# A change to a kernel

A Trainium2 kernel in raw Bass. Each change is traced through the code before it is run; then its result is given, and at the end why.

## The inputs

The reference program's inputs, by name, type and shape:

~~~text
L0_attn_x: float32 [4, 2048, 256]
L0_attn_w_qkv: float32 [768, 256]
L0_attn_w_out: float32 [256, 256]
L0_ffn_w_router: float32 [8, 256]
L0_ffn_w_gate: float32 [512, 256]
L0_ffn_w_down: float32 [8, 256, 512]
L0_c: float32 [4, 256]
L0_wmod: float32 [256, 1536]
~~~

## The kernel

This version passes the check below. Parts that the changes do not touch are left out, as marked.

~~~python
from contextlib import ExitStack
import concourse.bass as bass
from concourse import mybir
F32 = mybir.dt.float32
BF16 = mybir.dt.bfloat16
F32R = mybir.dt.float32r
I32 = mybir.dt.int32
ALU = mybir.AluOpType
ACT = mybir.ActivationFunctionType
AX_X = mybir.AxisListType.X
P = 128
D = 256
DC = D // P
# ... lines 14 to 19 left out
BATCH = 4
SEQ = 2048
TOK = BATCH * SEQ
TILES = TOK // P
GT = 4
GROUPS = TILES // GT
GW = GT * P
TPB = SEQ // P
E = 8
F = 512
FC = F // P
CAP = 1280
SLOTS = E * CAP
ROW = D + 4 + D
BW = 256
BS = CAP // BW
# ... lines 36 to 38 left out
NR = 29
def adaln_block(nc, x, wqkv, wo, wr, wg, wd, c, wmod, out, xe, mod_rows):
    with ExitStack() as ctx:
# ... lines 42 to 48 left out
        QT = sb("QT", [P, 2, DC, GW])
        QM = sb("QM", [P, 2, 2, DC, P])
        KT = sb("KT", [P, 2, DC, GW])
        VA = sb("VA", [P, 2, GT, H, SW])
        hT = sb("hT", [P, 2, DC, GW], F32R)
        N1 = sb("N1", [P, GT, D])
        N2 = sb("N2", [P, GT, D])
        Hrow = sb("Hrow", [P, 2, GT, ROW])
# ... lines 57 to 72 left out
        saca2 = sb("saca2", [P, 2 * DC])
        MB = sb("MB", [P, BATCH, 3, D])
        ident = sb("ident", [P, P])
        tri = sb("tri", [P, 2, P])
        before = sb("before", [P, P], BF16)
# ... lines 78 to 102 left out
        lg = sb("lg", [P, GT, E])
        pos = sb("pos", [P, GT, E])
# ... lines 105 to 116 left out
        pick = sb("pick", [P, 2, GT, E])
        slot = sb("slot", [P, 2, GT])
        sloti = sb("sloti", [P, 2, 2, GT], I32)
# ... lines 120 to 157 left out
        PJ = [ps("PJ0"), ps("PJ1")]
        SCW = ctx.enter_context(nc.psum_tensor("SCW", [P, 4, 512], F32))
        SC = [SCW[:, k, :] for k in range(2)]
        KR, MA = SCW[:, 2, :], SCW[:, 3, :]
# ... lines 162 to 164 left out
        lg_ps = PJ[1][:, P:2 * P].rearrange("p (t w) -> p t w", t=GT)
        pos_ps = PJ[1][:, 0:GT * E].rearrange("p (t e) -> p t e", t=GT)
# ... lines 167 to 180 left out
        gb_in = [sem("gb_in0"), sem("gb_in1")]
        mb_in = sem("mb_in")
# ... lines 183 to 190 left out
        pj_read = sem("pj_read")
# ... lines 192 to 194 left out
        h_raw = sem("h_raw")
# ... lines 196 to 200 left out
        knt_full = sem("knt_full")
        kn_done = sem("kn_done")
        state_full = sem("state_full")
# ... lines 204 to 206 left out
        on_full = sem("on_full")
# ... lines 208 to 220 left out
        n2_ready = sem("n2_ready")
        last_rows = sem("last_rows")
        h2_scaled = sem("h2_scaled")
        h2_done = sem("h2_done")
        h2t_full = sem("h2t_full")
        h2t_done = sem("h2t_done")
        wr_zero = sem("wr_zero")
        lgt_full = sem("lgt_full")
        lgt_done = sem("lgt_done")
        lg_full = sem("lg_full")
        taken = sem("taken")
        route = sem("route")
        gexp = sem("gexp")
        numbered = sem("numbered")
        col2_full = sem("col2_full")
        col2_done = sem("col2_done")
        pos_full = sem("pos_full")
        breath = sem("breath")
        rested = sem("rested")
        sent = [sem("sent0"), sem("sent1")]
# ... lines 241 to 258 left out
        def at_least(eng, s, n):
            if not (isinstance(n, int) and n <= 0):
                eng.wait_ge(s, n)
        def run_slots(slot, early=None):
            for n in range(-8, TILES + 10):
                slot(n // 8, n % 8, n)
                if early and n < 8:
# ... lines 266 to 271 stand in the diff
            return (it - back) // 2 if isinstance(it, int) else (it - back) // 2
        def headslot(r):
            return [2 * r, 2 * r + 1]
        @block.sync
        def _(sp):
# ... lines 277 to 282 left out
            for dst, src in ((w_o[:], wo), (w_r[:, :, 0:E], wr), (w_g_raw, wg)):
                sp.dma_start(dst, src).then_inc(w_in, 16)
            sp.wait_ge(gate_fix, 5)
            sp.dma_start(mod_rows, mod12.rearrange("p k d -> p (k d)")).then_inc(mb_in, 16)
# ... lines 287 to 289 left out
            sp.wait_ge(mb_in, 16)
            sp.dma_start(MB[:].rearrange("p b k d -> p b (k d)"),
                         mod_rows[:, 0:3 * D].unsqueeze(0).to_broadcast([P, BATCH, 3 * D])).then_inc(mb_in, 16)
# ... lines 293 to 298 left out
            def leave(i, k):
                g = i * 2 + k
                sp.wait_ge(x1_done, g * GT + GT)
                sp.dma_start(out[bass.ds(g * GW, GW), :].rearrange("(t p) d -> p t d", p=P),
                             X[:, bass.ds(g * GT, GT), :]).then_inc(stored, 16)
                at_least(sp, sent[k], i * 128)
                sp.dma_start(Hrow[:, k, :, D + 4:ROW],
                             mod_rows[bass.ds(i // 2, 1), 3 * D:4 * D].unsqueeze(1).to_broadcast([P, GT, D])
                             ).then_inc(gb_in[k], 16)
# ... lines 308 to 313 left out
            def load_wd(ep, k, n):
# ... lines 315 to 317 left out
                sp.dma_start(WD_raw[k].rearrange("p f n -> p (f n)"),
                             wd[bass.ds((ep * 2 + k) * P, P), :]).then_inc(wd_in[k], 16)
            sp.wait_ge(last_rows, 1)
            sp.wait_ge(h2t_done, 2 * GROUPS)
            load_wd(0, 0, 0)
            for k in range(2):
                sp.wait_ge(sent[k], 128 * (GROUPS // 2))
            sp.wait_ge(av_done, TILES)
            sp.wait_ge(route, NR * GROUPS)
            def load_rows(ep, s, n):
                S = ep * (2 * BS) + s
                if n >= BS:
                    sp.wait_ge(ys_done, 2 * (S - BS) + 2)
# ... lines 331 to 342 left out
        def _(pool):
            pool.memset(w_r[:], 0.0).then_inc(wr_zero, 1)
            pool.memset(erow[:], 0.0).then_inc(fills, 1)
            pool.memset(ident[:], 1.0).then_inc(fills, 1)
# ... lines 347 to 375 left out
            def breather(k):
                pool.tensor_tensor(idle[:, k:k + 1], mhalf[:, 0:1], mhalf[:, 0:1], ALU.add).then_inc(breath, 1)
            def slot_(it, j, n):
                T = it * 8 + j
# ... lines 380 to 395 stand in the diff
                def modulate():
                    hp = 1 - gp
                    if gn == 1 and q == 2:
                        pool.wait_ge(mb_in, 32)
                    b = halves(it, 0 if gp == 1 else 1)
                    if gn >= 3 and q == 2:
                        pool.wait_ge(sent[hp], 128 * ((it - 1) if gp == 0 else it))
                    if q == 2:
                        number(gn - 1)
                    pool.wait_ge(n2_ready, 4 * (G - 1) + 2 * (q - 1))
                    breather(2 * q - 4)
                    for t in (2 * q - 4, 2 * q - 3):
                        pool.tensor_tensor(Hrow[:, hp, t, 0:D], N2[:, t, :],
                                           MB[:, bass.ds(b, 1), 2, :].rearrange("p a d -> p (a d)"),
                                           ALU.mult).then_inc(h2_scaled, 1)
                    pool.wait_ge(h2_scaled, 4 * (G - 1) + 2 * (q - 1))
                    breather(2 * q - 3)
                    for t in (2 * q - 4, 2 * q - 3):
# ... lines 414 to 425 stand in the diff
                paced = tile_ok(n) and group_ok(gn - 3)
                if paced and q == 0:
# ... lines 428 to 439 stand in the diff
                        send(1)
                if q == 0 and group_ok(gn + 1) and gn >= 0:
                    for cidx in range(DC):
                        pool.wait_ge(h_hi, 2 * (G + 1) + cidx + 1)
                        pool.tensor_tensor(hT[:, 1, cidx, :], hT_raw[:, cidx, :], hT[:, 0, cidx, :].bitcast(F32),
# ... lines 445 to 448 left out
                def deviations(rs, vp, nm, nb, s_vp, s_pow, s_rstd, count):
# ... lines 450 to 452 left out
                    pool.tensor_tensor(nb[:], nm[:], rs[:], ALU.mult).then_inc(s_rstd, 1)
                if paced and q == 2:
                    pool.wait_ge(sc_full[1], 2 * T + 2)
                    send_row(2, 1)
                    pool.wait_ge(knt_full, T + 1)
# ... lines 458 to 460 left out
                if paced and q == 2:
                    pool.wait_ge(state_full, T + 1)
# ... lines 463 to 465 left out
                if tile_ok(n - 1) and n % TPB == 1:
                    if n == 1:
                        pool.wait_ge(w_in, 48)
                        pool.wait_ge(mb_in, 32)
                    at_least(pool, op_full, T - 1)
                    pool.tensor_tensor(w_og[:], w_o[:], MB[:, n // TPB:n // TPB + 1, 0, :]
                                       .to_broadcast([P, DC, D]), ALU.mult).then_inc(w_og_done, 1)
                if paced and q == 1:
                    pool.wait_ge(knt_full, T + 1)
                    send_row(1, 1)
                    pool.wait_ge(state_full, T + 1)
# ... lines 477 to 483 stand in the diff
                if q == 1 and gn == GROUPS + 1:
# ... lines 485 to 492 stand in the diff
            def down_lo(ep, k):
                pool.wait_ge(wd_hi, ep * 2 + k + 1)
                pool.tensor_tensor(WD[k][1], WD_raw[k], WD[k][0].bitcast(F32), ALU.subtract).then_inc(wd_lo, 1)
            def give_back(ep, s, n):
                S = ep * (2 * BS) + s
                if s % BS == 2 and not (n >= 100 and s >= BS):
                    down_lo(*((ep, 1) if s < BS else (ep + 1, 0)))
# ... lines 500 to 506 stand in the diff
                    pool.indirect_dma_start(
                        out, bass.IndirectOffsetOnAxis(desti[s % 2][:, a:a + 1], 0), Ys[s % 2][:, a, :], None,
                        bounds_check=TOK - 1, oob_is_err=False, compute_op=ALU.add).then_inc(y_sent[s % 2], 16)
            down_lo(0, 0)
            pool.wait_ge(stored, 16 * GROUPS)
# ... lines 512 to 521 left out
        def _(act):
# ... lines 523 to 529 left out
            def early(j):
# ... lines 531 to 541 left out
                if j == 11:
                    act.wait_ge(consts, N_CONST)
                    act.dma_start(xe[:, 0:D + 4].rearrange("(p n) r -> p n r", p=P),
                                  erow[:].to_broadcast([P, SLOTS // P, D + 4])).then_inc(init_out, 16)
            def stage1_transposed(it, G, cidx, bcol):
                N = G + 1
                act.wait_ge(pj_full, 8 * N + 2)
                act.activation(hT_raw[:, cidx, :], PJ[cidx][:], ACT.Identity,
                               scale=saca[:, DC + cidx, bass.ds(bcol, 1)],
                               bias=saca[:, cidx, bass.ds(bcol, 1)]).then_inc(h_raw, 1)
            def stage1_hi(G, cidx):
                N = G + 1
                act.wait_ge(h_raw, 2 * N + cidx + 1)
                act.activation(hT[:, 0, cidx, :], hT_raw[:, cidx, :], ACT.Copy).then_inc(h_hi, 1)
            def stage1_qk(G, m, npar, n_next):
# ... lines 557 to 562 left out
                dst = QT if m < 2 else KT
                act.activation(EX[:, m % 2, :], PJ[m % 2][:], ACT.Exp)
                act.activation(dst[:, npar, m % 2, :], PJ[m % 2][:], ACT.Relu).then_inc(pj_read, 1)
# ... lines 566 to 568 left out
            def ln2_norm(it, G, gn, gp):
                act.wait_ge(rstd2, G)
                if gn == GROUPS:
                    act.wait_ge(h_lo, 2 * GROUPS)
                elif gn >= 2:
                    act.wait_ge(h2_scaled, 4 * (G - 1))
                for t in range(GT):
                    normalise(N1[:, t, :] if gn == GROUPS else N2[:, t, :], t, (G - 1) * GT + t, rs2, nb2, n2_ready)
            def ln1_norm(G, gl):
                L = G + 2
                act.wait_ge(rstd1, L + 1)
                if gl >= 1:
# ... lines 581 to 588 stand in the diff
                act.wait_ge(phi_done, (T + 1 - q1) + 4)
                if n >= 1:
                    act.wait_ge(sc_full[0], 2 * T)
                    act.wait_ge(sc_full[1], 2 * T)
                for odd in range(2):
                    act.activation(QM[:, 1 - tp, odd], QT[:, g1, :, q1 * P:(q1 + 1) * P], ACT.Copy,
                                   scale=parity[:, odd:odd + 1]).then_inc(q_masked, 1)
            def stage1_v(G, u, npar, n_next):
# ... lines 597 to 600 left out
                act.activation(VA[:, npar, 2 * u:2 * u + 2, :, 0:DH],
                               PJ[u][:].rearrange("p (t h e) -> p t h e", t=2, h=H),
                               ACT.Copy).then_inc(pj_read, 1)
            def slot_(it, j, n):
                T = it * 8 + j
                G = it * 2 + j // 4
                gn, q, gp = n // 4, j % 4, (j // 4) % 2
# ... lines 608 to 634 stand in the diff
                    act.activation(Hrow[:, gp, :, 0:D], N1[:], ACT.Copy).then_inc(last_rows, 1)
                if stage1:
                    if q == 1:
                        stage1_qk(G, 0, npar, nx)
                    elif q == 2:
# ... lines 640 to 642 left out
                if stage1 and q == 0:
# ... lines 644 to 646 left out
                    stage1_transposed(it, G, 0, bcol)
                if tile_ok(n):
                    act.wait_ge(knt_full, T + 1)
                    at_least(act, state_full, T - 1)
                    act.activation(Kn[:, tp, :], KR[:, 0:D], ACT.Copy).then_inc(kn_done, 1)
                if tile_ok(n - 1):
# ... lines 653 to 658 stand in the diff
                    stage1_hi(G, 1)
                if tile_ok(n + 1) and q == 3:
                    next_tile_queries(T, q, gp, tp, n)
                if tile_ok(n):
                    act.wait_ge(av_done, T + 1)
                    if n >= 1:
                        act.wait_ge(on_full, T)
                    act.activation(OTs[:].rearrange("p (c b) i -> p b c i", c=DC), OB, ACT.Copy).then_inc(ot_done, 1)
                if q == 2 and group_ok(gn - 1):
                    ln2_norm(it, G, gn, gp)
                if q == 3 and group_ok(gn + 2):
                    ln1_norm(G, gn + 2)
                if stage1:
                    if q == 1:
                        stage1_qk(G, 1, npar, nx)
                    elif q == 2:
# ... lines 675 to 682 stand in the diff
            act.wait_ge(dve_setup, 2)
            run_slots(slot_, early)
            def hidden(ep, s, n):
                S = ep * (2 * BS) + s
                for hh in range(2):
                    act.wait_ge(gate_full, 2 * S + hh + 1)
                    if n >= 2:
                        act.wait_ge(hid_lo, 2 * (S - 2) + hh + 1)
                        act.wait_ge(y_full, S - 1)
# ... lines 692 to 694 left out
                    act.wait_ge(silu_done, 2 * S + hh + 1)
                    act.activation(hid[s % 2][0][:, f, :], hid_raw[s % 2][:, f, :], ACT.Copy).then_inc(hid_hi, 1)
            def slots_hi(ep, s, n):
                S = ep * (2 * BS) + s
                act.wait_ge(xt_full, S + 1)
                if n >= 2:
                    act.wait_ge(gate_full, 2 * (S - 1))
# ... lines 702 to 728 left out
        def _(dve):
            dve.memset(VA[:], 1.0).then_inc(dve_setup, 1)
            def early(j):
                if j == 0:
                    dve.wait_ge(consts, N_CONST)
                    dve.tensor_reduce(parity[:, 0:1], pairmask[:], AX_X, ALU.add).then_inc(gate_fix, 1)
                    dve.wait_ge(gate_fix, 1)
                    dve.tensor_scalar(parity[:, 1:2], parity[:, 0:1], -1.0, 1.0, ALU.mult, ALU.add).then_inc(dve_setup, 1)
# ... lines 737 to 774 left out
            def normalise_heads(T, first, second):
                on = MD[:].rearrange("p (h w) -> p h w", h=H)
                dve.wait_ge(on_full, T)
                dve.tensor_scalar(den[:].unsqueeze(2), on[:, :, DH:DH + 1], DEN_EPS, None, ALU.max).then_inc(den_done, 1)
                first()
                dve.wait_ge(den_done, T)
                dve.reciprocal(rden[:], den[:]).then_inc(rden_done, 1)
                second()
                dve.wait_ge(rden_done, T)
                at_least(dve, at_full, T - 1)
                dve.tensor_tensor(An[:], on[:, :, 0:DH], rden[:].unsqueeze(2).to_broadcast([P, H, DH]),
                                  ALU.mult).then_inc(an_done, 1)
            def state(it, T, j):
# ... lines 788 to 791 left out
                dve.scalar_tensor_tensor(Sbd[:].rearrange("p c s w -> p (c s) w")[:, :, 0:SW],
                                         SB[:, 0:DC * 2 * SW].rearrange("p (h w) -> p h w", h=DC * 2),
                                         keep_it, headmask[:], ALU.mult, ALU.mult).then_inc(sbd_done, 1)
            def phi(G, m, npar):
                N = G + 1
                dst = (QT if m < 2 else KT)[:, npar, m % 2, :]
                dve.wait_ge(pj_read, 6 * N + m + 1)
                dve.scalar_tensor_tensor(dst, dst, 1.0, EX[:, m % 2, :], ALU.add, ALU.min).then_inc(phi_done, 1)
            def ln_tail(st, mv, vp, nm, s_ag, s_vp, count):
# ... lines 801 to 804 left out
                dve.tensor_scalar(vp[:].unsqueeze(2), mv[:, :, 1:2], LN_EPS, None, ALU.add).then_inc(s_vp, 1)
# ... lines 806 to 815 left out
            def done(ins):
                ins.then_inc(route, 1)
            def choose(g, k):
                if k == 0:
                    dve.wait_ge(taken, 2 * g + 1)
                else:
                    dve.wait_ge(route, NR * g + k)
                if k == 0:
                    done(dve.tensor_reduce(lmax[:], lg[:], AX_X, ALU.max))
                elif k == 1:
                    done(dve.tensor_tensor(lp[:], lg[:], wide(lmax[:]), ALU.subtract))
                elif k == 2:
                    done(dve.tensor_scalar(lp[:], lp[:], -104.0, None, ALU.max))
                elif k == 3:
                    done(dve.scalar_tensor_tensor(cand[:], lp[:], 0.0, revb, ALU.is_equal, ALU.mult))
                elif k == 4:
                    done(dve.tensor_reduce(rk[:, 0, :], cand[:], AX_X, ALU.max))
                elif k == 5:
                    done(dve.tensor_tensor(oh[:, 0], revb, wide(rk[:, 0, :]), ALU.is_equal))
                elif k == 6:
                    done(dve.scalar_tensor_tensor(lp2[:], oh[:, 0], -1.0e30, lp[:], ALU.mult, ALU.add))
                elif k == 7:
                    done(dve.tensor_reduce(m2[:], lp2[:], AX_X, ALU.max))
                elif k == 8:
                    done(dve.tensor_tensor(cand[:], lp2[:], wide(m2[:]), ALU.is_equal))
                elif k == 9:
                    done(dve.tensor_tensor(cand[:], cand[:], revb, ALU.mult))
                elif k == 10:
                    done(dve.tensor_reduce(rk[:, 1, :], cand[:], AX_X, ALU.max))
                elif k == 11:
# ... lines 846 to 852 stand in the diff
                    dve.wait_ge(gexp, 2 * g + 2)
                elif k <= 8:
                    dve.wait_ge(route, NR * g + before_step[k])
                if k == 0:
                    done(dve.tensor_scalar(drop[:], pos[:], float(CAP), BIG, ALU.is_ge, ALU.mult))
                    done(dve.tensor_tensor(pbase[:], pos[:], base[:].unsqueeze(1).to_broadcast([P, GT, E]), ALU.add))
                    done(dve.tensor_reduce(msum[:], mask[:].rearrange("p t e -> p e t"), AX_X, ALU.add))
                    done(dve.tensor_reduce(esum[:], ee[:], AX_X, ALU.add))
                elif k == 1:
                    done(dve.tensor_tensor(pbase[:], pbase[:], drop[:], ALU.add))
                    done(dve.reciprocal(esum[:], esum[:]))
                    done(dve.tensor_tensor(macc[:], macc[:], msum[:], ALU.add))
                elif k == 2:
                    done(dve.tensor_tensor(pick[:], oh[:], pbase[:].unsqueeze(1).to_broadcast([P, 2, GT, E]),
                                           ALU.mult))
                    done(dve.tensor_tensor(gk[:], e12[:], esum[:].unsqueeze(1).to_broadcast([P, 2, GT]), ALU.mult))
# ... lines 869 to 876 stand in the diff
                    done(dve.tensor_reduce(esum[:], gk[:].rearrange("p k t -> p t k"), AX_X, ALU.add))
                elif k == 6:
                    done(dve.tensor_scalar(esum[:], esum[:], 1e-6, None, ALU.add))
                elif k == 7:
                    done(dve.reciprocal(esum[:], esum[:]))
                elif k == 8:
                    row = Hrow[:, pg].rearrange("p t r -> p r t")
                    done(dve.tensor_tensor(row[:, D:D + 2, :], gk[:],
                                           esum[:].unsqueeze(1).to_broadcast([P, 2, GT]), ALU.mult))
            def place_expert(pg):
                row = Hrow[:, pg].rearrange("p t r -> p r t")
                dve.tensor_scalar(row[:, D + 3:D + 4, :], rk[:, 0:1, :], -1.0, float(E), ALU.mult, ALU.add)
            def slot_(it, j, n):
                T = it * 8 + j
                G = it * 2 + j // 4
                gn, q, gp = n // 4, j % 4, (j // 4) % 2
                npar = 1 - gp
# ... lines 894 to 922 stand in the diff
                    ln1_stats(it, G, gp)
                if stage1 and q >= 2:
                    phi(G, 2 * q - 3, npar)
                between()
                if q == 2 and group_ok(gn - 1) and gn != GROUPS:
                    ln_tail(st2, mv2, vp2, nm2, ag2, vpe2, G)
                between()
                if tile_ok(n):
                    state(it, T, j)
                between()
                if stage1 and q in (1, 2):
                    phi(G, 2 * (q - 1), npar)
                between()
# ... lines 936 to 941 stand in the diff
                    at_least(dve, x1_done, T - 1)
                    dve.tensor_tensor(xt, xt, MD[:, 0:D], ALU.add).then_inc(x1_done, 1)
                between()
                if tile_ok(n - 2):
                    if not tile_ok(n - 1):
                        dve.wait_ge(x1_done, T - 1)
                    dve.bn_stats(st2[:, (j - 2) % 4, :], X[:, bass.ds(T - 2, 1), :].rearrange("p a d -> p (a d)")
# ... lines 949 to 953 left out
                if q == 1 and group_ok(gn - 1) and gn != GROUPS:
                    dve.wait_ge(bn2, 4 * G)
                if q == 0 and group_ok(gn + 2) and gn < 1:
                    ln1_stats(it, G, gp)
                if q == 1 and group_ok(gn + 2):
# ... lines 959 to 968 stand in the diff
                    for t in range(GT):
                        row = N1[:, t, :]
                        dve.tensor_tensor(row, row, MB[:, BATCH - 1, 2, :], ALU.mult).then_inc(h2_scaled, 1)
                    for t in range(GT):
                        row = N1[:, t, :]
                        dve.wait_ge(h2_scaled, 4 * (GROUPS - 1) + t + 1)
                        dve.tensor_tensor(row, row, MB[:, BATCH - 1, 1, :], ALU.add).then_inc(h2_done, 1)
            run_slots(slot_, early)
            def slots_lo(S, par):
                dve.wait_ge(xt_hi, S + 1)
# ... lines 979 to 981 left out
            def hidden_lo(S, par):
                for hh in range(2):
                    f = slice(2 * hh, 2 * hh + 2)
                    dve.wait_ge(hid_hi, 2 * S + hh + 1)
                    dve.tensor_tensor(hid[par][1][:, f, :], hid_raw[par][:, f, :],
                                      hid[par][0][:, f, :].bitcast(F32), ALU.subtract).then_inc(hid_lo, 1)
            def slot_meta(ep, s, n):
                S, par = ep * (2 * BS) + s, s % 2
                t = bs[par]
                first, other, wa, wb, w = (t[:, 2 * i:2 * i + 2].unsqueeze(2) for i in range(5))
                row = Xr[s % BS]
                eno = eid[:, bass.ds(ep * 2 + s // BS, 1)]
                dve.wait_ge(rows_in[s % BS], 16 * (ep * 2 + s // BS + 1))
                dve.tensor_scalar(first, row[:, :, D + 3:D + 4], eno, None, ALU.is_equal).then_inc(meta, 1)
                if n >= 2:
                    dve.wait_ge(y_sent[par], 32 * (ep * BS + s // 2))
                dve.tensor_copy(desti[par][:].unsqueeze(2), row[:, :, D + 2:D + 3]).then_inc(meta, 1)
                dve.wait_ge(meta, 5 * S + 1)
                dve.tensor_scalar(other, first, -1.0, 1.0, ALU.mult, ALU.add).then_inc(meta, 1)
                dve.tensor_tensor(wa, row[:, :, D:D + 1], first, ALU.mult)
                dve.wait_ge(meta, 5 * S + 3)
                dve.tensor_tensor(wb, row[:, :, D + 1:D + 2], other, ALU.mult).then_inc(meta, 1)
                dve.wait_ge(meta, 5 * S + 4)
                dve.tensor_tensor(w, wa, wb, ALU.add).then_inc(meta, 1)
            def weighted_rows(ep, s):
                S, par = ep * (2 * BS) + s, s % 2
                dve.wait_ge(y_full, S + 1)
                dve.wait_ge(meta, 5 * S + 5)
                for a in range(2):
                    dve.scalar_tensor_tensor(Ys[par][:, a, :], (MA, MD)[par][:, a * D:(a + 1) * D],
                                             bs[par][:, 8 + a:9 + a], Xr[s % BS][:, a, D + 4:ROW],
                                             ALU.mult, ALU.mult).then_inc(ys_done, 1)
# ... lines 1014 to 1031 left out
        def _(pe):
# ... lines 1033 to 1099 left out
            def add_to_state(T, q, gp, tp, j):
# ... lines 1101 to 1112 left out
                last.then_inc(state_full, 1)
# ... lines 1114 to 1126 left out
            def stage1_transposes(G, gn):
# ... lines 1128 to 1130 left out
                if group_ok(gn - 2):
                    pe.wait_ge(h2t_done, 2 * (G - 2) + 2)
# ... lines 1133 to 1136 left out
            def stage1_qk(G, m):
# ... lines 1138 to 1140 left out
                if m == 0:
                    pe.wait_ge(h_raw, 2 * N + 2)
                    pe.wait_ge(h_hi, 2 * N + 2)
                elif m >= 2:
                    pe.wait_ge(pj_read, 6 * N + m - 1)
# ... lines 1146 to 1152 left out
            def stage1_v(G, u):
                N = G + 1
                pe.wait_ge(pj_read, 6 * N + 3 + u)
                for t in range(2):
                    for cc in range(DC):
                        for i, (hp, wp) in enumerate(SPLIT):
                            last = mm(PJ[u][:, t * D:(t + 1) * D],
                                      hT[:, hp, cc, (2 * u + t) * P:(2 * u + t + 1) * P],
# ... lines 1161 to 1206 stand in the diff
                    mm(all_[:, t + 1:GT, :], ones[:], mask[:, t:t + 1, :].to_broadcast([P, GT - 1 - t, E]),
                       start=False, stop=True, skip_group_check=True)
                mm(all_, ones[:], macc[:].unsqueeze(1).to_broadcast([P, GT, E]), start=False, stop=True,
                   skip_group_check=True).then_inc(pos_full, 1)
            def slot_(it, j, n):
                T = it * 8 + j
                G = it * 2 + j // 4
# ... lines 1214 to 1227 stand in the diff
                    elif q == 2:
# ... lines 1229 to 1240 stand in the diff
                    key_rows(T, q, gp)
                    from_tile(T, G, q, gp, tp, 0)
                if tile_ok(n - 1):
                    attention_columns(T)
# ... lines 1245 to 1249 left out
                if stage1:
                    if q == 1:
                        if group_ok(gn - 2):
                            pe.wait_ge(taken, 2 * (G - 2) + 1)
                        stage1_qk(G, 1)
                    elif q == 2:
                        stage1_qk(G, 3)
                    elif q == 3:
# ... lines 1258 to 1265 stand in the diff
            def slot_columns(ep, s, n):
                S, par = ep * (2 * BS) + s, s % 2
                pe.wait_ge(rows_in[s % BS], 16 * (ep * 2 + s // BS + 1))
                if n >= 2:
                    pe.wait_ge(xt_lo, S - 1)
# ... lines 1271 to 1275 left out
            def gate(ep, s, n):
                S, par = ep * (2 * BS) + s, s % 2
                pe.wait_ge(xt_lo, S + 1)
                for hh in range(2):
                    if n >= 1:
                        pe.wait_ge(silu_done, 2 * (S - 1) + hh + 1)
# ... lines 1282 to 1288 left out
            def down(ep, s, n):
                S, par, k = ep * (2 * BS) + s, s % 2, s // BS
                if n >= 2:
                    pe.wait_ge(ys_done, 2 * (S - 1))
                pe.wait_ge(hid_lo, 2 * S + 2)
# ... lines 1294 to 1317 left out
def kernel(L0_attn_x, L0_attn_w_qkv, L0_attn_w_out, L0_ffn_w_router, L0_ffn_w_gate, L0_ffn_w_down, L0_c, L0_wmod):
# ... lines 1319 to 1338 left out
    xe = nc.dram_tensor("slot_rows", (SLOTS, ROW), F32, kind="Internal").ap()
# ... lines 1340 to 1343 left out
~~~

## The check

Each version is built for the chip and then run in the instruction-level simulator with its race detector on. The run must end, and the outputs must be finite and agree with the reference within bounds. A version can fail by a data race, a semaphore race, a deadlock, NaN or inf, wrong values, a read of memory that it has not written, or a refusal by the build. The simulator fills memory that was never written with NaN and refuses most reads of bytes that still belong to an earlier tile.

## Change 1, to the kernel above

~~~diff
--- before.py
+++ after.py
@@ -266,6 +266,11 @@
                     early(n + 8)
         def tile_ok(n):
             return 0 <= n < TILES
+        def routing(n):
+            late = {TILES - 3: "pick", TILES - 2: "place", TILES - 1: "columns", TILES: "pick", TILES + 1: "place"}
+            if n in late:
+                return (n + 1) // 4 - 2 if n != TILES + 1 else GROUPS - 2, late[n]
+            return n // 4 - 2, (("columns", "first", "second", "place")[n % 4] if n // 4 - 2 != GROUPS - 2 else None)
         def group_ok(n):
             return 0 <= n < GROUPS
         def halves(it, back):
@@ -380,16 +385,20 @@
                 G = it * 2 + j // 4
                 gn, q, gp, tp = n // 4, j % 4, (j // 4) % 2, j % 2
                 leaving = q < 2 and group_ok(gn - 3)
-                if leaving and q == 0:
-                    at_least(pool, rested, G - 3)
-                    pool.wait_ge(gb_in[1 - gp], 16 * ((it - 1) if gp == 0 else it))
-                    pool.wait_ge(route, NR * (G - 3) + NR)
-                    pool.wait_ge(numbered, G - 3 + 1)
+                def departure(g):
+                    at_least(pool, rested, g)
+                    pool.wait_ge(gb_in[g % 2], 16 * (g // 2 + 1))
+                    pool.wait_ge(route, NR * g + NR)
+                    pool.wait_ge(numbered, g + 1)
+                    if g == GROUPS - 2:
+                        pool.wait_ge(h2_done, 4 * g + 4)
                     pool.tensor_tensor(idle[:, 5:6], mhalf[:, 0:1], mhalf[:, 0:1], ALU.add).then_inc(rested, 1)
-                    if gn - 3 == GROUPS - 1:
+                    if g == GROUPS - 1:
                         pool.wait_ge(last_rows, 1)
-                    if gn == 3:
+                    if g == 0:
                         pool.wait_ge(init_out, 16)
+                if leaving and q == 0 and gn != GROUPS:
+                    departure(gn - 3)
                 def number(g):
                     pool.iota(Hrow[:, g % 2, :, D + 2:D + 3].rearrange("p t o -> p (t o)"), [[P, GT]], base=g * GW,
                               channel_multiplier=1, allow_small_or_imprecise_dtypes=True).then_inc(numbered, 1)
@@ -414,12 +423,13 @@
                         pool.tensor_tensor(Hrow[:, hp, t, 0:D], Hrow[:, hp, t, 0:D],
                                            MB[:, bass.ds(b, 1), 1, :].rearrange("p a d -> p (a d)"),
                                            ALU.add).then_inc(h2_done, 1)
-                if q == 3 and group_ok(gn - 1) and gn != GROUPS:
+                if q == 3 and group_ok(gn - 1) and gn < GROUPS - 1:
                     modulate()
                 def send_row(t, k):
+                    par = 1 if TILES - 1 <= n <= TILES + 1 else 1 - gp
                     pool.indirect_dma_start(
-                        xe, bass.IndirectOffsetOnAxis(sloti[:, 1 - gp, k, t:t + 1], 0), Hrow[:, 1 - gp, t, :], None,
-                        bounds_check=SLOTS - 1, oob_is_err=False).then_inc(sent[1 - gp], 16)
+                        xe, bass.IndirectOffsetOnAxis(sloti[:, par, k, t:t + 1], 0), Hrow[:, par, t, :], None,
+                        bounds_check=SLOTS - 1, oob_is_err=False).then_inc(sent[par], 16)
                 def send(t):
                     for k in range(2):
                         send_row(t, k)
@@ -428,12 +438,22 @@
                     send_row(0, 0)
                     pool.wait_ge(knt_full, T + 1)
                     send_row(0, 1)
+                if n == TILES - 1:
+                    departure(GROUPS - 3)
+                    send_row(0, 0)
+                    pool.wait_ge(knt_full, TILES)
+                    send_row(0, 1)
+                    pool.wait_ge(state_full, TILES)
+                    send_row(1, 0)
+                    pool.wait_ge(sent[0], 128 * (GROUPS // 2 - 1))
+                    number(GROUPS - 2)
                 if n == TILES:
-                    send_row(0, 0)
+                    pool.wait_ge(on_full, TILES)
+                    send_row(1, 1)
                     pool.wait_ge(at_full, TILES)
-                    send_row(0, 1)
+                    send_row(2, 0)
                     pool.wait_ge(op_full, TILES)
-                    send_row(1, 0)
+                    send_row(2, 1)
                 if leaving and gn > GROUPS:
                     send(2 * q)
                     if q == 0:
@@ -477,7 +497,7 @@
                     send_row(2, 0)
                 if q == 1 and gn == GROUPS:
                     deviations(rs2, vp2, nm2, nb2, vpe2, pow2, rstd2, G)
-                if q == 2 and group_ok(gn - 1) and gn != GROUPS:
+                if q == 2 and group_ok(gn - 1) and gn < GROUPS - 1:
                     modulate()
                 if leaving and q == 1 and gn > GROUPS:
                     send(3)
@@ -485,8 +505,6 @@
                     pool.wait_ge(sent[(GROUPS - 1) % 2], 128 * (GROUPS // 2 - 1))
                     number(GROUPS - 1)
                 if n == TILES + 1:
-                    send_row(1, 1)
-                    send(2)
                     send(3)
             pool.wait_ge(consts, N_CONST)
             run_slots(slot_)
@@ -500,7 +518,7 @@
                 if s % BS == 0 and n >= 1:
                     pool.wait_ge(y_sent[0], 32 * (ep * BS + (s + 1) // 2))
                     pool.wait_ge(y_sent[1], 32 * (ep * BS + s // 2))
-                pool.wait_ge(breath, 4 * (GROUPS - 1) + S)
+                pool.wait_ge(breath, 4 * (GROUPS - 2) + S)
                 pool.wait_ge(ys_done, 2 * S + 2)
                 breather(4)
                 for a in range(2):
@@ -581,8 +599,8 @@
                     act.wait_ge(h_lo, 2 * L)
                 for t in range(GT):
                     normalise(N1[:, t, :], t, L * GT + t, rs1, nb1, n1_ready)
-            def take(dst, src, s_full, G):
-                act.wait_ge(s_full, G - 1)
+            def take(dst, src, s_full, g):
+                act.wait_ge(s_full, g + 1)
                 act.activation(dst[:], src, ACT.Copy).then_inc(taken, 1)
             def next_tile_queries(T, q, gp, tp, n):
                 q1, g1 = (q + 1) % 4, (gp if q < 3 else 1 - gp)
@@ -608,27 +626,31 @@
                 npar, nx = 1 - gp, n // 4 + 1
                 tp = j % 2
                 stage1 = group_ok(nx)
-                if q == 1 and group_ok(gn - 2):
-                    act.wait_ge(lgt_full, G - 1)
+                g, step = routing(n)
+                routed = group_ok(g)
+                if routed and step in ("first", "pick"):
+                    act.wait_ge(lgt_full, g + 1)
                     act.activation(lgT[:], PJ[1][:, 0:P], ACT.Copy).then_inc(lgt_done, 1)
                 if tile_ok(n + 1) and q != 3:
                     next_tile_queries(T, q, gp, tp, n)
-                if q == 1 and group_ok(gn - 2):
-                    take(lg, lg_ps[:, :, 0:E], lg_full, G)
-                if q == 3 and group_ok(gn - 2):
-                    take(pos, pos_ps, pos_full, G)
-                if q == 0 and group_ok(gn - 2):
+                if routed and step in ("first", "pick"):
+                    take(lg, lg_ps[:, :, 0:E], lg_full, g)
+                if routed and step == "place":
+                    take(pos, pos_ps, pos_full, g)
+                def columns_out():
                     for cidx in range(DC):
-                        act.wait_ge(h2t_full, 2 * (G - 2) + cidx + 1)
-                        if gn >= 3:
-                            act.wait_ge(lg_full, G - 2)
-                        if gn == GROUPS + 1:
+                        act.wait_ge(h2t_full, 2 * g + cidx + 1)
+                        if g >= 1:
+                            act.wait_ge(lg_full, g)
+                        if g >= GROUPS - 2:
                             act.wait_ge(col2_done, 1)
                             act.activation(h2T[:, cidx, :], PJ[cidx][:], ACT.Identity,
                                            scale=saca2[:, DC + cidx:DC + cidx + 1],
                                            bias=saca2[:, cidx:cidx + 1]).then_inc(h2t_done, 1)
                         else:
                             act.activation(h2T[:, cidx, :], PJ[cidx][:], ACT.Copy).then_inc(h2t_done, 1)
+                if routed and step == "columns" and n != TILES - 1:
+                    columns_out()
                 if q == 3 and gn == GROUPS + 1:
                     act.wait_ge(h2_done, 4 * GROUPS)
                     act.wait_ge(sent[gp], 128 * (GROUPS // 2 - 1))
@@ -653,6 +675,8 @@
                     act.wait_ge(at_full, T)
                     at_least(act, op_full, T - 1)
                     act.activation(ATs[:].rearrange("p c i -> p (c i)"), MA[:, 0:D], ACT.Copy).then_inc(at_done, 1)
+                if n == TILES - 1:
+                    columns_out()
                 if stage1 and q == 0:
                     stage1_transposed(it, G, 1, bcol)
                     stage1_hi(G, 0)
@@ -675,8 +699,7 @@
                         stage1_qk(G, 3, npar, nx)
                     elif q == 3:
                         stage1_v(G, 1, npar, nx)
-                if q == 2 and group_ok(gn - 2):
-                    g = G - 2
+                if routed and (step == "second" or step == "pick"):
                     act.wait_ge(route, NR * g + 8)
                     act.activation(ee[:], lp[:], ACT.Exp).then_inc(gexp, 1)
                     act.activation(e12[:, 1, :], m2[:], ACT.Exp).then_inc(gexp, 1)
@@ -846,7 +869,8 @@
                     done(dve.tensor_tensor(oh[:, 1], revb, wide(rk[:, 1, :]), ALU.is_equal))
                 elif k == 12:
                     done(dve.tensor_tensor(mask[:], oh[:, 0], oh[:, 1], ALU.add))
-            def place(it, g, pg, gn, k):
+            def place(g, k):
+                pg = g % 2
                 before_step = (13, 17, 20, 22, 23, 25, 26, 27, 28, 29)
                 if k == 0:
                     dve.wait_ge(taken, 2 * g + 2)
@@ -869,8 +893,8 @@
                 elif k == 3:
                     done(dve.tensor_reduce(slot[:], pick[:], AX_X, ALU.add))
                 elif k == 4:
-                    if gn >= 4:
-                        dve.wait_ge(sent[pg], 128 * (it - 1))
+                    if g >= 2:
+                        dve.wait_ge(sent[pg], 128 * (g // 2))
                     done(dve.tensor_copy(sloti[:, pg], slot[:]))
                     done(dve.scalar_tensor_tensor(gk[:], slot[:], BIG / 2, gk[:], ALU.is_lt, ALU.mult))
                 elif k == 5:
@@ -894,29 +918,31 @@
                 tp = j % 2
                 stage1 = group_ok(gn + 1)
                 small = [0]
-                hold = [q == 1 and gn == GROUPS]
+                hold = [n in (TILES, TILES + 1)]
+                g, step = routing(n)
+                routed = group_ok(g)
                 def between():
                     if hold[0]:
                         return
                     k = small[0]
                     small[0] += 1
-                    if group_ok(gn - 2):
-                        if q == 1 and k < 8:
-                            choose(G - 2, k)
-                        if q == 2 and k < 5:
-                            choose(G - 2, k + 8)
-                        if q == 3 and k < 9:
-                            place(it, G - 2, gp, gn, k)
+                    if routed:
+                        if step == "first" and k < 8 or step == "pick" and k < 13:
+                            choose(g, k)
+                        if step == "second" and k < 5:
+                            choose(g, k + 8)
+                        if step == "place" and k < 9:
+                            place(g, k)
                 if tile_ok(n):
                     masked_scores(T, 0, tp, n)
                     masked_scores(T, 1, tp, n)
-                if q == 3 and group_ok(gn - 2):
-                    if gn == GROUPS + 1:
-                        dve.wait_ge(sent[gp], 128 * (GROUPS // 2 - 1))
+                if routed and step == "place":
+                    if g >= GROUPS - 3:
+                        dve.wait_ge(sent[g % 2], 128 * (g // 2))
                     if tile_ok(n - 1):
-                        normalise_heads(T, lambda: place_expert(gp), lambda: None)
+                        normalise_heads(T, lambda: place_expert(g % 2), lambda: None)
                     else:
-                        place_expert(gp)
+                        place_expert(g % 2)
                 elif tile_ok(n - 1):
                     normalise_heads(T, between, between)
                 if q == 0 and group_ok(gn + 2) and gn >= 1:
@@ -936,6 +962,10 @@
                 if q == 2 and group_ok(gn + 2):
                     ln_tail(st1, mv1, vp1, nm1, ag1, vpe1, G + 3)
                 between()
+                if n == TILES:
+                    hold[0] = False
+                    while small[0] < 13:
+                        between()
                 if tile_ok(n - 1):
                     xt = X[:, bass.ds(T - 1, 1), :].rearrange("p a d -> p (a d)")
                     dve.wait_ge(op_full, T)
@@ -959,10 +989,21 @@
                     dve.wait_ge(bn1, 4 * (G + 3))
                 while small[0] < 13:
                     between()
-                if n == TILES + 1:
+                if n == TILES - 3:
                     dve.wait_ge(col2_full, 1)
-                    dve.tensor_copy(saca2[:].unsqueeze(2), KR.rearrange("p (m i) -> p m i", m=2 * DC)[:, :, 0:1]
+                    dve.tensor_copy(saca2[:].unsqueeze(2), PJ[0][:].rearrange("p (m i) -> p m i", m=2 * DC)[:, :, 0:1]
                                     ).then_inc(col2_done, 1)
+                if n == TILES - 1:
+                    dve.wait_ge(mb_in, 32)
+                    dve.wait_ge(n2_ready, 4 * (GROUPS - 1))
+                    dve.wait_ge(sent[0], 128 * (GROUPS // 2 - 1))
+                    for t in range(GT):
+                        dve.tensor_tensor(Hrow[:, 0, t, 0:D], N2[:, t, :], MB[:, BATCH - 1, 2, :],
+                                          ALU.mult).then_inc(h2_scaled, 1)
+                    for t in range(GT):
+                        dve.wait_ge(h2_scaled, 4 * (GROUPS - 2) + t + 1)
+                        dve.tensor_tensor(Hrow[:, 0, t, 0:D], Hrow[:, 0, t, 0:D], MB[:, BATCH - 1, 1, :],
+                                          ALU.add).then_inc(h2_done, 1)
                 if n == TILES + 3:
                     dve.wait_ge(mb_in, 32)
                     dve.wait_ge(h2t_full, 2 * GROUPS)
@@ -1161,46 +1202,48 @@
                                       w_qkv[:, wp, cc, 2 * D:3 * D], start=(cc + i == 0),
                                       stop=(cc == DC - 1 and i == len(SPLIT) - 1))
                 last.then_inc(pj_full, 1)
-            def h2_transposes(G, gn, hp):
-                if gn == GROUPS + 1:
-                    pe.wait_ge(n2_ready, 4 * GROUPS)
+            def h2_transposes(g, gn):
+                if g >= GROUPS - 2:
+                    pe.wait_ge(n2_ready, 4 * g + 4)
                 else:
-                    pe.wait_ge(h2_done, 4 * (G - 1))
-                if gn >= 3:
-                    pe.wait_ge(taken, 2 * (G - 2))
-                if group_ok(gn):
-                    pe.wait_ge(pj_read, 6 * G + 6)
+                    pe.wait_ge(h2_done, 4 * g + 4)
+                if g >= 1:
+                    pe.wait_ge(taken, 2 * g)
+                if group_ok(gn) and g < GROUPS - 2:
+                    pe.wait_ge(pj_read, 6 * gn + 6)
                 else:
-                    pe.wait_ge(h2t_done, 2 * (G - 2))
+                    pe.wait_ge(h2t_done, 2 * g)
+                if g == GROUPS - 2:
+                    pe.wait_ge(col2_done, 1)
                 for cc in range(DC):
                     for t in range(GT):
-                        row = N1[:, t, :] if gn == GROUPS + 1 else Hrow[:, hp, t, 0:D]
-                        last = pe.transpose(PJ[cc][:, t * P:(t + 1) * P], row[:, cc * P:(cc + 1) * P], ident[:])
+                        row = N1 if g == GROUPS - 1 else N2 if g == GROUPS - 2 else Hrow[:, g % 2]
+                        last = pe.transpose(PJ[cc][:, t * P:(t + 1) * P], row[:, t, cc * P:(cc + 1) * P], ident[:])
                     last.then_inc(h2t_full, 1)
             def second_columns():
                 pe.wait_ge(mb_in, 32)
-                pe.wait_ge(kn_done, TILES)
+                pe.wait_ge(h2t_done, 2 * (GROUPS - 2))
+                pe.wait_ge(pj_read, 6 * GROUPS)
                 for m in range(2 * DC):
-                    last = pe.transpose(KR[:, m * P:(m + 1) * P],
+                    last = pe.transpose(PJ[0][:, m * P:(m + 1) * P],
                                         MB[:, BATCH - 1, 1 + m // DC, (m % DC) * P:(m % DC + 1) * P], ident[:])
                 last.then_inc(col2_full, 1)
-            def logits(G, stage1):
+            def logits(g, gn, stage1):
                 if stage1:
-                    pe.wait_ge(h_raw, 2 * (G + 1) + 2)
-                pe.wait_ge(h2t_done, 2 * (G - 2) + 2)
+                    pe.wait_ge(h_raw, 2 * (gn + 1) + 2)
+                pe.wait_ge(h2t_done, 2 * g + 2)
                 for cc in range(DC):
                     for t in range(GT):
                         last = mm(PJ[1][32 * t:32 * t + 32, 0:P], w_r[:, cc, :], h2T[:, cc, t * P:(t + 1) * P],
                                   start=(cc == 0), stop=(cc == DC - 1), skip_group_check=True)
                 last.then_inc(lgt_full, 1)
-            def logit_rows(G):
-                pe.wait_ge(lgt_done, G - 1)
+            def logit_rows(g):
+                pe.wait_ge(lgt_done, g + 1)
                 pe.transpose(PJ[1][:, P:2 * P], lgT[:], ident[:]).then_inc(lg_full, 1)
-            def positions(G, T, n):
-                g = G - 2
+            def positions(g, gn):
                 pe.wait_ge(route, NR * g + 13)
-                if group_ok(n // 4 + 1):
-                    pe.wait_ge(pj_read, 6 * (G + 1) + 4)
+                if group_ok(gn + 1):
+                    pe.wait_ge(pj_read, 6 * (gn + 1) + 4)
                 all_ = pos_ps
                 mm(all_, before[:], mask[:], start=True, stop=True, skip_group_check=True)
                 for t in range(GT - 1):
@@ -1214,14 +1257,16 @@
                 gn, q, gp = n // 4, j % 4, (j // 4) % 2
                 tp = j % 2
                 stage1 = group_ok(gn + 1)
+                g, step = routing(n)
+                routed = group_ok(g)
                 if tile_ok(n):
                     scores(T, q, gp, tp)
-                if q == 1 and group_ok(gn - 2):
-                    logit_rows(G)
-                if n == TILES + 1:
+                if routed and step in ("first", "pick"):
+                    logit_rows(g)
+                if n == TILES - 3:
                     second_columns()
-                if q == 0 and group_ok(gn - 2):
-                    h2_transposes(G, gn, gp)
+                if routed and step == "columns" and n != TILES - 1:
+                    h2_transposes(g, gn)
                 if stage1:
                     if q == 1:
                         stage1_qk(G, 0)
@@ -1229,12 +1274,14 @@
                         stage1_qk(G, 2)
                     elif q == 3:
                         stage1_v(G, 0)
-                if q == 3 and group_ok(gn - 2):
-                    positions(G, T, n)
+                if routed and step == "place":
+                    positions(g, gn)
                 if tile_ok(n - 1):
                     head_rows(T)
                 if tile_ok(n):
                     from_state(T, q, gp)
+                if n == TILES - 1:
+                    h2_transposes(g, gn)
                 if stage1 and q == 0:
                     stage1_transposes(G, gn)
                 if tile_ok(n):
@@ -1258,8 +1305,8 @@
                         if group_ok(gn - 2):
                             pe.wait_ge(taken, 2 * (G - 2) + 2)
                         stage1_v(G, 1)
-                if q == 0 and group_ok(gn - 2):
-                    logits(G, stage1)
+                if routed and step == "columns":
+                    logits(g, gn, stage1)
             run_slots(slot_, early)
             pe.wait_ge(route, NR * GROUPS)
             pe.wait_ge(w_lo, 2)
~~~

### Trace

1. Hunks in order.
- `routing(n)` maps a slot to (group, step).
- Pool: `departure(g)` factored out; `modulate` limited to `gn < GROUPS - 1`; `send_row` gets `par`; sends of group 13 moved to slots 63 to 65; `number(14)` moved to 63; the `breath` base becomes 4*(GROUPS-2).
- ACT: `take` is indexed by g; `columns_out` moves at slot 63 and uses `saca2` for g >= 14; the exponentials follow "second" or "pick".
- DVE: `place(g, k)`; `hold` on slots 64 and 65; a flush at 64; the `saca2` copy at slot 61 from PJ[0]; modulation of group 14 into `Hrow[:, 0]` at 63.
- PE: `h2_transposes(g, gn)` reads N2 for g = 14; `second_columns` moves to PJ[0] at slot 61; `logits`, `logit_rows` and `positions` are indexed by g.

2. The map, with TILES = 64 and GROUPS = 16. n=60 gives (13, columns). n=61 gives (62//4-2 = 13, pick), n=62 (13, place), n=63 (14, columns), n=64 (65//4-2 = 14, pick), n=65 (14, place). n=66 and 67 give (14, None). n=68..71 give group 15 with columns, first, second, place. A middle slot n=33 gives (6, first), as before. Each group gets each step once, so `taken` runs 27, 28 (group 13), 29, 30 (14), 31, 32 (15), and `route` still rises 29 per group.

3. Does "pick" at 61 wait in a circle? PE ends slot 60 with `logits(13)`, giving `lgt_full` 14. At 61 ACT copies lgT, PE's `logit_rows` gives `lg_full` 14, ACT's `take` gives `taken` 27, and DVE runs `choose(13, 0..12)`, finished by `while small[0] < 13`. ACT's `wait_ge(route, NR * g + 8)` comes after its Kn, ATs and OTs copies, so the DVE add that waits on `op_full` does not depend on it. No cycle.

4. `place(13)` at 62: PE `positions(13, 15)` waits route 13*29+13, all from DVE slot 61, and stands before `head_rows`. ACT takes pos early in 62. DVE's first `between` follows `normalise_heads` and waits `taken` 28. Step 4 waits `sent[1]` 128*6, groups 1 to 11 odd, sent by slot 58. Then `ln_tail` for group 14 runs, feeding rstd2 and the `ln2_norm` of slot 62. That chain asks nothing of slot 63.

5. `second_columns` in PJ[0] at 61. The old wait on `kn_done` guarded KR, which is no longer written. The new waits are `h2t_done` 28 (ACT read group 13 out of both PJ banks) and `pj_read` 96 (all stage 1 reads). DVE's copy waits `col2_full`; the next PJ[0] writer is `h2_transposes(14)`, which waits `col2_done` 1. The view [P, 4, 128] taken at column 0 gives [P, 4, 1], matching `saca2[:].unsqueeze(2)`. The Trainium skill's PSUM page says two engines on one bank and quadrant raise a collision; here every pair on PJ[0] is separated by a semaphore.

6. `h2_transposes(14)` at 63 waits `n2_ready` 60, `taken` 28, `h2t_done` 28 and `col2_done`. N2 holds group 14 from `ln2_norm` at slot 62 (G=15, increments up to 60). Is PJ[1] free? pos was read before `taken` 28, lg before 27. The affine moves to ACT: scale `saca2[DC+cidx]` came from MB row 2, bias `saca2[cidx]` from MB row 1, the same multiply and add as `modulate`. Group 14 is in batch 3, which is BATCH-1. Values agree.

7. Can PE and ACT block each other at 63? PE: `h2_transposes`, then `key_rows`, `from_tile`, `attention_columns`, and last `logits(14)` waiting `h2t_done` 30. ACT: Kn (knt_full 64), ATs (at_full 63), `columns_out`, then OTs. Its waits, `h2t_full` 29 and 30 and `lg_full` 14, are all met by earlier PE work, and `col2_done` 1 by DVE's copy at slot 61; h2T is free by `lg_full` 14. `logits` stands last in PE's slot, so `av_done` for OTs is not behind it.

8. DVE modulation at 63. Is `Hrow[:, 0]` still being sent? `sent[0]` 896 is seven groups, 0 to 12 even; group 12's eight rows leave in paced slots 60 to 62 (some of those send lines are left out). Do `h2_scaled` increments from two engines mix? Pool stops at 14*4 = 56; ACT's `ln2_norm` waited `h2_scaled` 56 before raising `n2_ready` to 60, so DVE's 57 to 60 come after. Its `h2_scaled` 56+t+1 waits cover read-after-write. For `h2_done`, PE waited 56 at slot 60 ahead of the logits DVE consumed at 61. Ordered too.

9. N2 lifetime: `ln2_norm` at 66 writes N1, since `gn == GROUPS`. SP's later wd load follows `last_rows`, which follows `h2_done` 64, thus DVE's read. Any alias of N2 itself is declared in lines left out.

10. Pool sends. Slot 63: gp = 1, so 1-gp would be 0; `par` gives 1, right for group 13. `departure(13)` waits rested 13, gb_in[1] 16*7, route 14*29 and numbered 14; route implies `h2_done` 56 through PE's transposes. Rows: (0,0), (0,1), (1,0) at 63; (1,1), (2,0), (2,1) at 64; (3,0), (3,1) at 65: eight, so `sent[1]` reaches 896. The paced blocks run only for q below 3, so slot 63 sends nothing twice. `number(14)` waits `sent[0]` 896. Slot 68: `departure(14)` waits rested 14, gb_in[0] 128, route 15*29, numbered 15 and `h2_done` 60. Slot 72 uses parity 1.

11. Slots 64 and 65 on DVE. At 64 `hold` suppresses `between`, then it is cleared and `choose(14, 0..12)` runs. `taken` 29 needs ACT's lgT (lgt_full 15 from slot 63) and PE's early `logit_rows(14)`. mask is free: `positions(13)` finished before `taken` 28. lp, m2 and ee are free because `place(13)` waited `gexp` 28 and ACT waits route 14*29+8. At 65 the old release of `hold` applies (in left-out lines; that slot was held before too), then `place(14)`. `place_expert(0)` waits `sent[0]` 896.

12. ACT rewriting pos at 65: ACT waited route 14*29+8 at 64, past `place(13)`. lg at 64: `pos_full` 14 followed all of `choose(13)`. Both closed.

13. Group 15: `h2_transposes(15)` at 68 waits `taken` 30, `h2t_done` 30 and `n2_ready` 64; `columns_out` waits `lg_full` 15. DVE slot 67 waits `h2t_full` 32, and PE slot 68 needs nothing from DVE past slot 65. No cycle.

14. `breath`: modulations cover groups 0 to 13, four breathers each, 56 = 4*(GROUPS-2). `give_back` at S=0 waits 56, reachable and exact.

15. Weighing: no fault was found. The riskiest new access is DVE's write of `Hrow[:, 0, t, 0:D]` at slot 63, closed by `dve.wait_ge(sent[0], 128 * (GROUPS // 2 - 1))` before it and by `h2_done` 60 in `departure(14)` after it. The remaining doubt is in left-out lines (the release of `hold`, aliases of N2). The forecast is a pass.

Verdict before the run: it passes the check (chance of passing: 85 in 100).

### Result

The version passed the check. It also gave the right result on a Trainium2 chip.

## Why change 1 passed

A near version deadlocked:

~~~text
DeadlockException: Deadlock detected!
simulate(): machine quiescent with 47 timeline(s) still parked — deadlock:
  core 0 I-13519: parked on SemWait { wait: SyncWait { sync_type: semaphore, id: 194, ant_name: Some("hid_lo"), wait_mode: sem_ge_imm, wait_value: Some(8), wait_reg: None }, receive_overhead_ns: 29 }
  core 0 I-13536: 
~~~

From that version to this one:

~~~diff
--- before.py
+++ after.py
@@ -519,5 +519,5 @@
                     pool.wait_ge(y_sent[0], 32 * (ep * BS + (s + 1) // 2))
                     pool.wait_ge(y_sent[1], 32 * (ep * BS + s // 2))
-                pool.wait_ge(breath, 4 * (GROUPS - 1) + S)
+                pool.wait_ge(breath, 4 * (GROUPS - 2) + S)
                 pool.wait_ge(ys_done, 2 * S + 2)
                 breather(4)
~~~

The place most easily broken is the start count of `give_back`. In the kernel before the change, `modulate` ran for `gn` 1 to 15, so 15 groups of four breathers gave 60 = 4*(GROUPS-1). The condition `gn < GROUPS - 1` leaves `gn` 1 to 14: 14 groups, 56 increments of `breath`. Group 14 is now modulated on DVE, which does not touch `breath`. At S = 0 `pool.wait_ge(breath, 4 * (GROUPS - 2) + S)` asks for exactly 56, and each later call finds one more from the `breather(4)` before it.

The near version asked for 60. The printed breathers end at 56, and the next, `breather(4)`, stands behind the wait on the same engine, so Pool waits for itself.

The message prints only a wait for `hid_lo` 8, not the breath wait, so the chain is likely this: no scatter raises `y_sent`, DVE stops in `slot_meta` at `dve.wait_ge(y_sent[par], 32 * (ep * BS + s // 2))` from n = 2, and `hidden_lo` never reaches its eighth increment. Only the breath line differs between the versions, so it is the cause. The rule comes from the code: a wait on a count that only its own engine raises must not exceed the increments issued ahead of it.

The trace in hindsight. Step 14 decided it: 14 groups of four breathers make 56, "reachable and exact". One false step: step 4, after the `sent[1]` wait at `place` step 4, says "Then `ln_tail` for group 14 runs". In the printed slot only `place` step 0 precedes `ln_tail` at slot 62; step 4 comes some `between()` calls later. The conclusion there stands. The result settles the doubts left open in steps 8, 9 and 11 over unprinted lines (some sends of group 12, aliases of N2, the release of `hold`). Step 13 also relied on an unprinted call, the one that computes the last group's statistics.

To carry over. When a change moves one group's work from an engine to another, recount every semaphore that the old engine raised in that work, and correct each later wait whose constant included increments that the new engine does not make.
